# A change to a kernel

A Trainium2 kernel in Tile. Each change is traced through the code before it is run; then its result is given, and at the end why.

## The inputs

From the reference program:

~~~python
kernel_name = 'mk_conv_attn_hybrid_d2_conv_nchw256_68f6f3'
~~~

The reference program's inputs, by name, type and shape:

~~~text
x: float32 [2, 256, 64, 64]
L0_conv_W_in: float32 [256, 512]
L0_conv_conv_w: float32 [256, 4]
L0_conv_conv_b: float32 [256]
L0_conv_W_x: float32 [256, 48]
L0_conv_W_dt: float32 [16, 256]
L0_conv_b_dt: float32 [256]
L0_conv_A_log: float32 [256, 16]
L0_conv_D: float32 [256]
L0_conv_W_out: float32 [256, 256]
L1_attn_ln_gamma: float32 [256]
L1_attn_ln_beta: float32 [256]
L1_attn_f_in_proj_w: float32 [1024, 256]
L1_attn_f_conv_w: float32 [512, 1, 4]
L1_attn_f_conv_b: float32 [512]
L1_attn_f_x_proj_w: float32 [48, 512]
L1_attn_f_dt_proj_w: float32 [512, 16]
L1_attn_f_dt_proj_b: float32 [512]
L1_attn_f_A_log: float32 [512, 16]
L1_attn_f_D: float32 [512]
L1_attn_f_out_proj_w: float32 [256, 512]
L1_attn_b_in_proj_w: float32 [1024, 256]
L1_attn_b_conv_w: float32 [512, 1, 4]
L1_attn_b_conv_b: float32 [512]
L1_attn_b_x_proj_w: float32 [48, 512]
L1_attn_b_dt_proj_w: float32 [512, 16]
L1_attn_b_dt_proj_b: float32 [512]
L1_attn_b_A_log: float32 [512, 16]
L1_attn_b_D: float32 [512]
L1_attn_b_out_proj_w: float32 [256, 512]
L1_ffn_Wr: float32 [256, 8]
L1_ffn_br: float32 [8]
L1_ffn_W1: float32 [8, 256, 256]
L1_ffn_b1: float32 [8, 256]
L1_ffn_g1: float32 [8, 256]
L1_ffn_be1: float32 [8, 256]
L1_ffn_m1: float32 [8, 256]
L1_ffn_v1: float32 [8, 256]
L1_ffn_W2: float32 [8, 256, 256]
L1_ffn_b2: float32 [8, 256]
L1_ffn_g2: float32 [8, 256]
L1_ffn_be2: float32 [8, 256]
L1_ffn_m2: float32 [8, 256]
L1_ffn_v2: float32 [8, 256]
L1_ffn_Wo: float32 [8, 256, 256]
L1_ffn_bo: float32 [8, 256]
~~~

## The kernel

This version passes the check below. Parts that the changes do not touch are left out, as marked.

~~~python
from contextlib import ExitStack
import concourse.bass as bass
import concourse.tile as tile
from concourse import mybir
from concourse.masks import make_identity
from concourse._compat import with_exitstack
F32 = mybir.dt.float32
AF = mybir.ActivationFunctionType
ALU = mybir.AluOpType
AX = mybir.AxisListType
P = 128
NB, C, L = 2, 256, 4096
KC = C // P
T = 512
NCH = L // T
NS = 16
DTR = 16
XC = 64
QN = 8
SG = 4
CG = P // SG
POOL_C = (0, 2, 5)
POOL_HALF = (4, 0)
SUMS = {(0, 0): (-1,), (2, 0): (0, 1), (4, 0): (2, 3), (6, 0): (4,), (7, 0): (5, 6)}
POOL_AT = {0: "b3", 1: "c0 b4", 2: "b5", 3: "c2 b6", 4: "b7", 5: "h4 b8", 6: "c5 b9", 7: "b10"}
HUGE = 1e37
TILES = [(r, col, (col - r) % 2) for r, col in ((0, 0), (1, 1), (0, 1), (1, 0))]
SLOTS = {
    2: dict(xs=(-23, -22), conv=(-20,), dbc=-16, dt=(-14, -13), z=(-10, -9), out=(7, 8)),
    4: dict(
        xs=(-31, -30, -24, -23), conv=(-26, -21), dbc=-17, dt=(-15, -13, -11, -9), z=(-6, -5, -3, -2),
# ... lines 32 to 37 stand in the diff
ACT_ROOM, ACT_BEHIND = 2.6, 1.2
V_CW, V_CB, V_DB, V_D, V_A = 0, 4, 5, 6, 7
NV = V_A + NS
M_B, M_G, M_BE, M_M, M_V = range(5)
class Scan:
    def __init__(self, params, din, batch, layer, flip):
        self.params, self.din, self.nj = params, din, din // P
        self.batch, self.layer, self.flip = batch, layer, flip
    def cols(self, c):
        c = NCH - 1 - c if self.flip else c
        return slice(c * T, (c + 1) * T)
class Slots:
    QUEUES = ("sp", "pe", "act", "dve0", "dve", "pool", "pe2")
    def __init__(self):
        self.at = {}
        self.products, self.acts, self.banks = {}, {}, []
    def count(self, slot, products=0, acts=0, banks=()):
        self.products[slot] = self.products.get(slot, 0) + products
        self.acts[slot + 1] = self.acts.get(slot + 1, 0) + acts
        self.banks.extend((slot, slot + n, 1) for n in banks)
    def put(self, slot, queue, fn):
        self.at.setdefault((slot, queue), []).append(fn)
# ... lines 60 to 63 left out
        for slot in range(first, end):
# ... lines 65 to 67 left out
def hybrid_kernel(ctx: ExitStack, tc: tile.TileContext, a: dict, out: bass.AP):
    nc = tc.nc
    PSUM = bass.MemoryType.PSUM
    DRAM = bass.MemoryType.DRAM
    const = ctx.enter_context(tc.tile_pool(name="const", bufs=1))
    drp = ctx.enter_context(tc.tile_pool(name="drp", bufs=1, space=DRAM))
    ident = const.tile([P, P], F32, name="ident")
    make_identity(nc, ident)
    columns = const.tile([P, 6], F32, name="columns")
    one_col, eps3, eps5, eps10, huge, mean_col = (columns[:, k : k + 1] for k in range(6))
    for column, value in (
        (one_col, 1.0), (eps3, 1e-3), (eps5, 1e-5), (eps10, 1e-10), (huge, HUGE), (mean_col, 1.0 / C),
# ... lines 80 to 95 left out
    t_dram = [drp.tile([P, KC, L], F32, name=f"t_dram{b}") for b in range(NB)]
    n2_dram = [drp.tile([P, NCH, KC, T], F32, name=f"n2_dram{b}") for b in range(NB)]
    nf_dram = [drp.tile([P, NCH, KC, T], F32, name=f"nf_dram{b}") for b in range(NB)]
    sc = const.tile([P, 2, E, KC], F32, name="sc")
    of = const.tile([P, 2, E, KC], F32, name="of")
    wr = const.tile([P, KC, E], F32, name="wr")
    br = const.tile([P, E], F32, name="br")
    early, u_dram, featured = {}, {}, set()
    def rsqrt(dst, src, eps, scale=1.0):
        nc.scalar.activation(dst, src, AF.Ln, bias=eps, scale=scale)
        nc.scalar.activation(dst, dst, AF.Exp, scale=-0.5)
    def over_channels(t):
        return t.rearrange("p (o t) -> p o t", o=1).to_broadcast([P, KC, T])
    with ExitStack() as st:
        wp = st.enter_context(tc.tile_pool(name="wp", bufs=1))
        wk = st.enter_context(tc.tile_pool(name="wk", bufs=1))
        bcp = st.enter_context(tc.tile_pool(name="bcp", bufs=4))
        bcd = st.enter_context(tc.tile_pool(name="bcd", bufs=2, space=DRAM))
        bqp = st.enter_context(tc.tile_pool(name="bqp", bufs=6))
        ps_y = st.enter_context(tc.tile_pool(name="ps_y", bufs=1, space=PSUM))
        ps_d = st.enter_context(tc.tile_pool(name="ps_d", bufs=2, space=PSUM))
        psp = st.enter_context(tc.tile_pool(name="psp", bufs=3, space=PSUM))
        lngb = const.tile([P, 2, KC], F32, name="lngb")
        nc.sync.dma_start(lngb, a["ln_gb"])
        one_row = const.tile([P, 1], F32, name="one_row")
        nc.sync.dma_start(one_row, a["one_row"])
        stack = const.tile([P, CG], F32, name="stack")
        nc.vector.tensor_reduce(
            stack, ident.rearrange("p (c s) -> p c s", s=SG), AX.X, ALU.add
        )
        half = const.tile([P, P // 2], F32, name="half")
        nc.vector.tensor_reduce(half, ident.rearrange("p (s c) -> p c s", s=2), AX.X, ALU.add)
        nc.vector.tensor_scalar(half, half, 0.5, None, ALU.mult)
        sl = Slots()
# ... lines 130 to 151 stand in the diff
                w["out"] = wp.tile([P, nj, C], F32, tag="w_out", name=f"w_out_{tag}")
                nc.sync.dma_start(w["out"], job.params["W_out"].rearrange("(j p) n -> p j n", p=P))
            def small():
# ... lines 155 to 160 stand in the diff
                    nc.scalar.mul(
                        w["conv"][:, j, k, :], half, w["vec"][:, j, V_CW + k : V_CW + k + 1]
                    )
            def diagonal(j):
                if j == 0:
                    job.diagonal = wp.tile([P, nj, P], F32, tag="w_d", name=f"w_d_{tag}")
                nc.scalar.mul(
                    job.diagonal[:, j, :].rearrange("p (q c) -> p q c", q=SG),
                    ident.rearrange("p (c q) -> p q c", q=SG), w["vec"][:, j, V_D : V_D + 1],
                )
# ... lines 171 to 188 stand in the diff
            return st6
        def group_norm(st6, jobs_of, tag):
            mv = wk.tile([P, KC, 2], F32, tag="mv", name=f"mv_{tag}")
            for k in range(KC):
                nc.vector.bn_aggr(mv[:, k, :], st6[:, k, :, :].rearrange("p c s -> p (c s)"))
            mean, var = mv[:, :, 0], mv[:, :, 1]
            g16 = wk.tile([P, T], F32, tag="th", name=f"g16_{tag}", bufs=3)
            g16, blk8 = g16[:, : P // 8], g16[:, P : 2 * P]
            nc.vector.tensor_reduce(g16, ident.rearrange("p (g k) -> p g k", k=8), AX.X, ALU.add)
            nc.vector.tensor_scalar(
                blk8.rearrange("p (g k) -> p g k", k=8),
                g16.rearrange("p (g o) -> p g o", o=1).to_broadcast([P, P // 8, 8]),
                1.0 / 8, None, ALU.mult,
            )
            ps = psp.tile([P, T], F32, tag="ps", name=f"gm_{tag}")
            nc.tensor.matmul(ps[:, :KC], blk8, mean, start=True, stop=True)
            dm = wk.tile([P, KC], F32, tag="dm", name=f"dm_{tag}")
            nc.vector.tensor_tensor(dm, mean, ps[:, :KC], ALU.subtract)
            nc.vector.tensor_tensor(dm, dm, dm, ALU.mult)
            nc.vector.tensor_tensor(dm, dm, var, ALU.add)
            nc.tensor.matmul(ps[:, KC : 2 * KC], blk8, dm, start=True, stop=True)
            gs = wp.tile([P, KC], F32, tag="gn_s", name=f"gn_s_{tag}", bufs=2)
            rsqrt(gs, ps[:, KC : 2 * KC], eps5)
            gb = wp.tile([P, KC], F32, tag="gn_b", name=f"gn_b_{tag}", bufs=2)
            nc.vector.scalar_tensor_tensor(gb, ps[:, :KC], -1.0, gs, ALU.mult, ALU.mult)
            jobs_of.gs, jobs_of.gb = gs, gb
        l0 = dict(W_in=a["l0_W_in"], W_x=a["l0_W_x"], W_dt=a["l0_W_dt"], W_out=a["l0_W_out"], vec=a["l0_vec"], bias=a["l0_bias"])
        lf, lb = (
            {k: a[f"{d}_{k}"] for k in ("W_in", "W_x", "W_dt", "W_out", "vec", "bias")} for d in "fb"
        )
        kinds = [(l0, 256, 0, False), (lf, 512, 1, False), (lb, 512, 1, True)]
        jobs = [Scan(p, d, b, layer, flip) for b in range(NB) for p, d, layer, flip in kinds]
        steps = [(job, c) for job in jobs for c in range(NCH)]
        starts = [sum(8 * job.nj for job, _ in steps[:i]) for i in range(len(steps) + 1)]
        cks = [{} for _ in steps]
        tags = [f"{n}_{c}" for n in range(len(jobs)) for c in range(NCH)]
        def norm(i):
# ... lines 226 to 231 stand in the diff
                def load():
                    alloc()
                    nc.sync.dma_start(ck["nx"], n2_dram[b][:, NCH - 1 - c, :, :])
                sl.put(s0 - 44, "sp", load)
                return
            def load_x():
                ck["x"] = wk.tile([P, KC, T], F32, tag="x", name=f"x_{tag}")
                src = t_dram[b] if job.layer else a["x"][b].rearrange("(k p) l -> p k l", p=P)
                nc.sync.dma_start(ck["x"], src[:, :, s])
            if job.layer == 0:
                def scale():
                    alloc()
                    for k in range(KC):
                        nc.scalar.activation(
                            ck["nx"][:, k, :], ck["x"][:, k, :], AF.Identity,
                            bias=job.gb[:, k : k + 1], scale=job.gs[:, k : k + 1],
                        )
                sl.put(s0 - 32, "sp", load_x)
                sl.put(s0 - 25, "act", scale)
                return
            def mean():
                ck["ps"] = psp.tile([P, T], F32, tag="ps", name=f"mean_{tag}")
# ... lines 254 to 257 left out
            def centre():
                ck["cen"] = wk.tile([P, KC, T], F32, tag="cen", name=f"cen_{tag}")
                nc.vector.tensor_tensor(ck["cen"], ck["x"], over_channels(ck["ps"]), ALU.subtract)
            def square():
                alloc()
                nc.scalar.activation(ck["nx"], ck["cen"], AF.Square)
            def variance():
                ck["var"] = psp.tile([P, T], F32, tag="ps", name=f"var_{tag}")
                for k in range(KC):
                    nc.tensor.matmul(
                        ck["var"], mean_w, ck["nx"][:, k, :], start=(k == 0), stop=(k == KC - 1)
                    )
            def roots():
                ck["r1"] = psp.tile([P, T], F32, tag="ps", name=f"r1_{tag}")
                rsqrt(ck["r1"], ck["var"], eps5)
                rsqrt(ck["var"], ck["var"], eps10, scale=1.0 + 1e-5)
            def divide():
                nc.vector.tensor_tensor(ck["nx"], ck["cen"], over_channels(ck["r1"]), ALU.mult)
                nc.vector.tensor_tensor(ck["cen"], ck["cen"], over_channels(ck["var"]), ALU.mult)
            def add():
                nc.gpsimd.tensor_tensor(ck["x"], ck["x"], ck["nx"], ALU.add)
            def affine():
                for k in range(KC):
                    nc.scalar.activation(
                        ck["nx"][:, k, :], ck["cen"][:, k, :], AF.Identity,
                        bias=lngb[:, 1, k : k + 1], scale=lngb[:, 0, k : k + 1],
                    )
# ... lines 285 to 293 stand in the diff
            s0 += 6 if c == 0 else 0
            sl.count(s0 - 44, 2, 0, (1,))
            sl.count(s0 - 43, 0, 1)
            sl.count(s0 - 41, 2, 4, (2,))
            sl.count(s0 - 40, 0, 0, (1,))
            sl.count(s0 - (36 if c else 39), 0, 2.3)
        def in_proj(job, ck, half, j, name):
            ps = psp.tile([P, T], F32, tag="ps", name=name)
# ... lines 302 to 314 stand in the diff
                    ps[0] = in_proj(job, ck, 0, j, f"xs_{tag}_{j}")
                def act():
                    pair = slice(j // 2 * 2, j // 2 * 2 + 2)
                    if j % 2 == 0:
                        ck["xs", j // 2] = wk.tile([P, 2, T + 3], F32, tag="xs", name=f"xs_{tag}_{j}")
                        nc.scalar.copy(ck["xs", j // 2][:, :, 0:3], job.kept[:, pair, :])
                    nc.scalar.copy(ck["xs", j // 2][:, j % 2, 3:], ps[0])
                    if j % 2:
                        nc.scalar.copy(job.kept[:, pair, :], ck["xs", j // 2][:, :, T:])
                return (0, "pe", pe), (1, "act", act)
            def conv(jp):
                v, th = {}, {}
                def pe():
                    for r in range(2):
                        v[r] = psp.tile([P, T], F32, tag="ps", name=f"conv_{tag}_{jp}{r}")
                    for k in range(5):
# ... lines 331 to 337 stand in the diff
                def act(r):
                    j = 2 * jp + r
                    th[r] = wk.tile([P, T], F32, tag="th", name=f"thx_{tag}_{j}", bufs=3)
# ... lines 341 to 349 stand in the diff
                    (2, "dve0", lambda: dve(0)), (3, "dve0", lambda: dve(1)),
                )
            def x_proj():
                v = {}
                def pe():
# ... lines 355 to 366 stand in the diff
                return (0, "pe", pe), (1, "act", act)
            def softplus(j):
                v = {}
# ... lines 370 to 376 stand in the diff
                    nc.scalar.activation(v["dt"], v["ps"], AF.Abs)
                    nc.scalar.activation(v["dt"], v["dt"], AF.Exp, scale=-1.0)
                    nc.scalar.activation(v["dt"], v["dt"], AF.Ln, bias=one_col)
                def dve():
                    nc.vector.scalar_tensor_tensor(v["dt"], v["ps"], 0.0, v["dt"], ALU.max, ALU.add)
                def pool():
# ... lines 383 to 390 stand in the diff
                    (0, "pe", pe), (1, "act", act), (2, "dve", dve), (2, "pool", pool),
                    (3, "sp", lambda: store("dt")), (4, "sp", lambda: store("xdt")),
                )
            def gate(j):
                v = {}
                def pe():
                    v["ps"] = in_proj(job, ck, 1, j, f"z_{tag}_{j}")
                def act():
# ... lines 399 to 407 stand in the diff
                for d, queue, fn in work:
# ... lines 409 to 415 stand in the diff
                put(at["dt"][j], softplus(j))
                sl.count(s0 + at["dt"][j], 1, 3, (2,))
                sl.count(s0 + at["z"][j], 2, 1, (2,))
            for jp in range(nj // 2):
                put(at["conv"][jp], conv(jp))
                sl.count(s0 + at["conv"][jp], 5, 1, (1, 2))
# ... lines 422 to 428 stand in the diff
        quads = [
            (i, jp, n) for i, (job, _) in enumerate(steps) for jp in range(job.nj // 2) for n in range(QN)
        ]
        nq = len(quads)
        bq, da, y = {}, {}, {}
        pending, wanted = [], []
        def at(g):
            i, jp, n = quads[g]
            return i, 2 * jp + n // SG, n % SG
        def load_states(i, h, sg):
            t = bcp.tile([P, T], F32, tag=f"bc{h}", name=f"bc{h}_{tags[i]}_{sg}", bufs=4)
            src = cks[i]["bc"][h, sg * SG : (sg + 1) * SG, :]
# ... lines 441 to 443 left out
            cks[i]["bc", h, sg] = t
        def load_rep(i, key, j):
            t = wk.tile([P, SG, T], F32, tag=f"r{key}", name=f"r{key}_{tags[i]}_{j}", bufs=2)
            src = cks[i]["rep", key, j].rearrange("(c o q) t -> c o (q t)", o=1, q=SG)
# ... lines 448 to 450 left out
            cks[i]["r" + key, j] = t
            if key == "dt":
# ... lines 453 to 457 left out
        def emit_cut(i, j):
            t, job = cks[i]["rdt", j], steps[i][0]
            a0 = cks[i]["a0", j] = wk.tile([P, 2, SG], F32, tag="a0", name=f"a0_{tags[i]}_{j}", bufs=2)
            for k in range(2):
                q = 2 * k + 1
                nc.scalar.activation(
                    a0[:, k, :], job.w["a"][:, j, q * SG : (q + 1) * SG], AF.Exp, scale=t[:, q, 0:1]
                )
            nc.scalar.activation(t[:, 1::2, 0], t[:, 1::2, 0], AF.Identity, scale=0.0, bias=huge)
        def load_later(i):
            for sg, (b, c) in enumerate(((-12, -6), (-10, -2), (-8, -2), (-6, 0))):
                pending.append((starts[i] + b, ("bc",), lambda sg=sg: load_states(i, 0, sg), i))
                pending.append((starts[i] + c, ("bc",), lambda sg=sg: load_states(i, 1, sg), i))
            for j in range(steps[i][0].nj):
                for key, off in (("xdt", (-10, -12)[j % 2]), ("dt", -9)):
                    pending.append(
                        (starts[i] + 8 * j + off, ("rep", key, j), lambda j=j, key=key: load_rep(i, key, j), i)
                    )
            pending.sort(key=lambda p: p[0])
# ... lines 477 to 481 left out
        def want_b(*gs):
            wanted.extend(g for g in gs if g < nq)
            while wanted:
                i, j, sg = at(wanted[0])
                if ("bc", 0, sg) not in cks[i] or ("rxdt", j) not in cks[i]:
# ... lines 487 to 490 left out
        def emit_b(g):
# ... lines 492 to 494 left out
            nc.gpsimd.tensor_tensor(bq[g], ck["rxdt", j], over_groups(ck["bc", 0, sg]), ALU.mult)
        def emit_decay(g, h):
# ... lines 497 to 500 left out
            da[g, h] = ps_d.tile([P, 2, T], F32, tag="da", name=f"da_{g}_{h}")
            for k in range(2):
                q = 2 * h + k
                nc.scalar.activation(
                    da[g, h][:, k, :], cks[i]["rdt", j][:, q, :], AF.Exp,
                    scale=steps[i][0].w["a"][:, j, q * SG + sg : q * SG + sg + 1],
                )
        def emit_join(g, h):
# ... lines 509 to 511 left out
            if c:
                nc.scalar.activation(
                    bq[g][:, q, 0:1], job.h[:, j, sg, q : q + 1], AF.Identity,
                    scale=cks[i]["a0", j][:, h, sg : sg + 1], bias=bq[g][:, q, 0:1],
# ... lines 516 to 519 left out
        def emit_scan(g, h):
# ... lines 521 to 524 left out
            nc.vector.tensor_tensor_scan(
                b if on_pool(g, h) else d, d, b,
                job.h[:, j, sg, 2 * h : 2 * h + 1] if c else 0.0, ALU.mult, ALU.add,
            )
        def emit_times_c(g, h):
            i, j, sg = at(g)
            d, two = da[g, h], slice(2 * h, 2 * h + 2)
            nc.vector.tensor_tensor(
                bq[g][:, two, :], d,
                cks[i]["bc", 1, sg].rearrange("p (o t) -> p o t", o=1).to_broadcast([P, 2, T]), ALU.mult,
            )
        def emit_carry(g, h):
            i, j, sg = at(g)
            d, two = da.pop((g, h)), slice(2 * h, 2 * h + 2)
            if not on_pool(g, h):
                nc.scalar.copy(steps[i][0].h[:, j, sg, two], d[:, :, T - 1])
        def emit_times_c_quad(g, groups=SG):
# ... lines 542 to 544 left out
            nc.gpsimd.tensor_tensor(
                b, b,
                cks[i]["bc", 1, sg].rearrange("p (o t) -> p o t", o=1).to_broadcast([P, groups, T]), ALU.mult,
# ... lines 548 to 555 left out
        def emit_skip(i, j):
            y[i, j] = ps_y.tile([P, T], F32, tag="y", name=f"y_{i}_{j}")
            nc.tensor.matmul(
                y[i, j], steps[i][0].diagonal[:, j, :], cks[i]["xc", j], start=True, stop=False
            )
        def emit_gate(i, j):
            sz = cks[i]["sz", j]
            nc.vector.scalar_tensor_tensor(sz, y.pop((i, j)), 0.5, sz, ALU.mult, ALU.mult)
# ... lines 564 to 574 left out
                v[m] = psp.tile([P, T], F32, tag="ps", name=f"o_{tag}_{m}")
# ... lines 576 to 593 left out
        def features(b, c, v, s0):
            featured.add((b, c))
            def mean():
                v["ps"] = psp.tile([P, T], F32, tag="ps", name=f"fmean_{b}{c}")
# ... lines 598 to 608 left out
            def variance():
# ... lines 610 to 614 left out
            def divide():
# ... lines 616 to 626 left out
        def scales():
            v, s0 = {}, starts[2]
            def load():
                v["bn"] = wk.tile([P, T], F32, tag="th", name="bn", bufs=3)
# ... lines 631 to 636 left out
            def shift():
                bn = v["bn"]
                nc.vector.tensor_tensor(sc, sc, bn[:, :, M_G], ALU.mult)
                nc.vector.tensor_tensor(of, bn[:, :, M_B], bn[:, :, M_M], ALU.subtract)
                nc.vector.tensor_tensor(of, of, sc, ALU.mult)
                nc.vector.tensor_tensor(of, of, bn[:, :, M_BE], ALU.add)
                nc.vector.tensor_scalar(wr, wr, 1.0 / NB, None, ALU.mult)
            sl.put(s0 - 17, "sp", load)
            sl.put(s0 - 12, "act", lambda: rsqrt(sc, v["bn"][:, :, M_V], eps3))
            sl.put(s0 - 11, "dve", shift)
        def experts():
            last = 2 * nq + 15
            banks = sorted(sl.banks, key=lambda r: r[0])
# ... lines 650 to 656 left out
            def sums_in(slot):
                n, h = divmod(slot % 16, 2)
                return 1.25 * len(SUMS.get((n, h), ())) + (1 if (n, h) in ((2, 0), (6, 0)) else 0)
# ... lines 660 to 662 left out
            def follows(l):
# ... lines 664 to 669 left out
                elif k:
# ... lines 671 to 673 left out
                if any(n >= len(times[w]) for w, n, _ in waits):
                    return None
                return max([todo[k][0] + 3] + [times[w][n] + d for w, n, d in waits])
            for slot in range(last):
                behind = max(0.0, behind) + sl.products.get(slot, 0) + sums_in(slot) - PE_ROOM
                act_behind = max(0.0, act_behind) + sl.acts.get(slot + 1, 0) - ACT_ROOM
                for l in (2, 1, 1, 0, 0):
                    at = follows(l)
                    if at is None or slot < at:
# ... lines 683 to 694 left out
        def emit_experts(put):
            ew, before = {}, {}
            def layer(x, dst, l, m, e, key):
                def pe():
                    ps = key["ps", l, m] = psp.tile([P, T], F32, tag="ps", name=f"e{l}{m}_{key['tag']}")
                    for k in range(KC):
                        nc.tensor.matmul(
                            ps, ew[l][:, k, m * P : (m + 1) * P], key[x][:, k, :],
                            start=(k == 0), stop=(k == KC - 1),
                        )
                def act():
                    if dst not in key:
                        key[dst] = wk.tile([P, KC, T], F32, tag=f"e{dst}", name=f"e{dst}_{key['tag']}")
                    if l == 2:
                        nc.scalar.copy(key[dst][:, m, :], key["ps", l, m])
                    else:
                        nc.scalar.activation(
                            key[dst][:, m, :], key["ps", l, m], AF.Relu,
                            bias=of[:, l, e, m : m + 1], scale=sc[:, l, e, m : m + 1],
                        )
                return pe, act
            def load_w(l, e, tag):
                ew[l] = wk.tile([P, KC, C], F32, tag=f"ew{l}", name=f"ew{l}_{tag}")
                nc.sync.dma_start(ew[l], a[("W1", "W2", "Wo")[l]][e].rearrange("(k p) n -> p k n", p=P))
            n = {}
            def load_n(b, c):
                n[b, c] = wk.tile([P, KC, T], F32, tag="en", name=f"en_{b}{c}")
                nc.sync.dma_start(n[b, c], nf_dram[b][:, c, :, :])
            def store(b, c, e, key, by):
                u = u_dram[b, c, e] = drp.tile([P, KC, T], F32, name=f"u_{b}{c}{e}")
                by.dma_start(u, key["u"])
            for b, c, e, times in put:
                key = {"tag": f"{b}{c}_{e}"}
                early[b, c] = e + 1
                if e == 0:
                    at = max(before.get(0, 0) + 3, min(r[0] for r in ready if r[1:] == (b, c)))
                    sl.put(at, "sp", lambda b=b, c=c: load_n(b, c))
                sl.put(times[0], "pe2", lambda b=b, c=c, key=key: key.update(n=n[b, c]))
                for l, (x, dst) in enumerate((("n", "h1"), ("h1", "h2"), ("h2", "u"))):
                    at = before.get(l, times[0] - 6) + 3
                    sl.put(at, "sp", lambda l=l, e=e, key=key: load_w(l, e, key["tag"]))
                    for m in range(KC):
                        slot = before[l] = times[l * KC + m]
                        pe, act = layer(x, dst, l, m, e, key)
# ... lines 739 to 741 left out
                queue = "pool" if times[-1] + 3 > 2 * nq - 8 else "sp"
                sl.put(times[-1] + 3, queue, lambda b=b, c=c, e=e, key=key, by=by: store(b, c, e, key, by))
        ready = []
        st6 = stats_of(0)
        for q in range(4):
# ... lines 747 to 749 left out
            )
            for k in range(KC):
                for h in range(2):
                    nc.vector.bn_stats(st6[:, k, 2 * q + h, :], t[:, k, h, :])
        group_norm(st6, jobs[0], "0")
        for i in range(len(steps)):
            norm(i)
            prepare(i)
            load_later(i)
            finish(i)
        scales()
        experts()
        st6 = stats_of(1)
# ... lines 763 to 769 stand in the diff
            def stat():
                for k in range(KC):
                    nc.vector.bn_stats(st6[:, k, n, :], v["x"][:, k, :])
# ... lines 773 to 780 stand in the diff
        emit_decay(0, 0)
        in_order()
        done = []
        for g in range(nq):
            i, jp, n = quads[g]
            for h in range(2):
                slot = 2 * g + h
                sl.run(slot, "sp")
                flush(slot)
                if (n, h) in ((2, 0), (6, 0)):
                    emit_skip(i, 2 * jp + n // SG)
                sl.run(slot, "pe")
                for m in SUMS.get((n, h), ()):
# ... lines 794 to 809 left out
                if h == 0:
                    for what in POOL_AT.get(n, "").split():
# ... lines 812 to 814 left out
                        elif what[0] == "h":
# ... lines 816 to 822 left out
        emit_gate(i, steps[i][0].nj - 1)
        sl.run_all(2 * nq, 2 * nq + 24)
        assert not sl.at
    with ExitStack() as st:
# ... lines 827 to 832 left out
        first = {(b, i): early.get((b, i), 0) for b in range(NB) for i in range(NCH)}
        rest, whole = [], []
        for i in range(NCH - 1, -1, -1):
            (whole if all(first[b, i] == E for b in range(NB)) else rest).append(i)
        rest.sort(key=lambda i: sum(first[b, i] for b in range(NB)))
        def load_n(i):
            if (0, i) in n:
                return
            for b in range(NB):
# ... lines 842 to 847 left out
        def layer_norm(i):
            for b in range(NB):
# ... lines 850 to 852 left out
                mean = psp.tile([P, T], F32, tag="ps", name=f"mean_m{i}{b}")
# ... lines 854 to 858 left out
                var = psp.tile([P, T], F32, tag="ps", name=f"var_m{i}{b}")
# ... lines 860 to 863 left out
                nc.vector.tensor_tensor(v, v, over_channels(r), ALU.mult)
        def both(i):
            n["sum", i] = mk.tile([P, KC, T], F32, tag="nm", name=f"nm_{i}", bufs=1)
            nc.gpsimd.tensor_tensor(n["sum", i], n[0, i], n[1, i], ALU.add)
        def logits(i):
            lt = psp.tile([P, q, E], F32, tag="ps", name=f"lt_{i}")
# ... lines 870 to 876 left out
            nc.vector.tensor_tensor(
                w, lt, br.rearrange("p (o e) -> p o e", o=1).to_broadcast([P, q, E]), ALU.add
# ... lines 879 to 886 left out
            nc.vector.tensor_reduce(sm, w, AX.X, ALU.add)
            nc.vector.reciprocal(sm, sm)
            nc.vector.tensor_tensor(w, w, over_experts(sm), ALU.mult)
        def spread(i):
            pt = psp.tile([P, T], F32, tag="ps", name=f"wt_{i}")
# ... lines 892 to 895 left out
            w_dram = drp.tile([E, T], F32, name=f"w_dram{i}")
# ... lines 897 to 903 left out
        def load_x(i):
            for b in range(NB):
                x[b, i] = mk.tile([P, KC, T], F32, tag="x", name=f"x_{i}{b}", bufs=6)
                nc.sync.dma_start(x[b, i], t_dram[b][:, :, i * T : (i + 1) * T])
        def bias(i):
            bi = mk.tile([P, KC, T], F32, tag="bi", name=f"bi_{i}", bufs=1)
            for m in range(KC):
                ps = psp.tile([P, T], F32, tag="ps", name=f"bi_{i}_{m}")
                nc.tensor.matmul(ps, bo[:, m * P : (m + 1) * P], wts[i], start=True, stop=True)
                nc.scalar.copy(bi[:, m, :], ps)
            for b in range(NB):
                nc.gpsimd.tensor_tensor(x[b, i], x[b, i], bi, ALU.add)
# ... lines 916 to 933 left out
        order = sorted(range(E), key=lambda e: e < first[NB - 1, rest[0]])
        def load_w(name, e):
            we[name, e] = mw.tile([P, KC, C], F32, name=f"{name}_{e}")
            nc.sync.dma_start(we[name, e], a[name][e].rearrange("(k p) n -> p k n", p=P))
        def layer(x, l, e, tag):
            h = mk.tile([P, KC, T], F32, tag=f"h{l}", name=f"h{l}_{tag}", bufs=2 + 2 * l)
            for m in range(KC):
                ps = psp.tile([P, T], F32, tag="ps", name=f"hp{l}_{tag}_{m}")
# ... lines 942 to 946 left out
                nc.scalar.activation(
                    h[:, m, :], ps, AF.Relu,
                    bias=of[:, l, e, m : m + 1], scale=sc[:, l, e, m : m + 1],
                )
            return h
        def weigh(b, i, e, h):
            nc.vector.tensor_tensor(h, h, over_channels(wb[i][:, e, :]), ALU.mult)
        def last_layer(b, i, e, h):
# ... lines 955 to 963 left out
            if ends:
                nc.vector.tensor_tensor(x[b, i], y[b, i], x[b, i], ALU.add)
                store(b, i)
        pairs = [
            (b, i, e) for i in rest
            for e in (order if i == rest[0] else range(E)) for b in range(NB) if e >= first[b, i]
        ]
        side = {i: [] for i in rest}
        for at, i in enumerate(rest):
# ... lines 973 to 977 left out
            ahead = []
            for j in whole[at : at + 1] + after:
                ahead += routes(j)
            every = max(1, len(now) // max(1, len(ahead)))
            while now or ahead:
                work += ahead[:1] + now[:every]
                ahead, now = ahead[1:], now[every:]
# ... lines 985 to 996 left out
        waiting = []
        done = {i: 0 for i in rest}
        count = {i: sum(p[1] == i for p in pairs) for i in rest}
        for at, (b, i, e) in enumerate(pairs):
# ... lines 1001 to 1003 left out
            h = layer(n[b, i], 0, e, f"{i}_{e}_{b}")
            h = layer(h, 1, e, f"{i}_{e}_{b}")
            if at == 0:
                logits(i)
            elif at == 1:
                spread(i)
            for p in {0: [], 1: [], 2: waiting[:1], 3: waiting[1:]}.get(at, waiting[-1:]):
# ... lines 1011 to 1024 left out
def kernel(**inputs):
# ... lines 1026 to 1029 left out
    def parts(v):
        v = v.reshape(-1, P, *v.shape[1:])
        return np.ascontiguousarray(np.swapaxes(v, 0, 1))
    def tiled(din):
        o = np.empty(din, np.int64)
        for jp in range(din // (2 * P)):
            for r, col, j in TILES:
                at, of = (2 * jp + r) * P + 64 * col, (2 * jp + j) * P + 64 * r
                o[at : at + 64] = np.arange(of, of + 64)
        return o
    def summed(din):
        return tiled(din).reshape(-1, CG, SG).swapaxes(1, 2).reshape(-1)
    def z_last(w):
        din = w.shape[1] // 2
        return np.concatenate([w[:, :din], w[:, din:][:, summed(din)]], axis=1)
    def vec(conv_w, conv_b, dt_b, D, A_log):
        o = tiled(len(D))
        conv_b, dt_b, D, A_log = conv_b[o], dt_b[o], D[o], A_log[summed(len(D))]
        cols = [conv_w.reshape(-1, 4), conv_b[:, None], dt_b[:, None], D[:, None]]
        nj = A_log.shape[0] // P
        decay = A_log.reshape(nj, SG, CG, NS // SG, SG).transpose(2, 4, 0, 1, 3).reshape(P, nj, NS)
        return np.concatenate([parts(np.concatenate(cols, axis=1)), decay], axis=2)
    def x_cols(w):
        w = w[tiled(w.shape[0])]
        o = np.zeros((w.shape[0], XC), w.dtype)
        o[:, :DTR] = w[:, :DTR]
        o[:, DTR + 1 : DTR + 1 + 2 * NS] = w[:, DTR:]
        return o
    def dt_rows(w, b):
        w, b = w[:, tiled(w.shape[1])], b[tiled(w.shape[1])]
        o = np.zeros((XC, w.shape[1]), w.dtype)
        o[:DTR] = w
        o[DTR] = b
        return o
    arrays = {"x": g["x"].reshape(NB, C, L)}
    def bias_row(b):
        o = np.zeros((P, len(b) // P, P // 2), b.dtype)
        o[:: P // 2] = b.reshape(-1, 2, P // 2).transpose(1, 0, 2)
        return o
    arrays["one_row"] = np.zeros((P, 1), np.float32)
    arrays["one_row"][DTR] = 1.0
    l0 = {k[8:]: v for k, v in g.items() if k.startswith("L0_conv_")}
    arrays["l0_W_in"] = z_last(l0["W_in"])
    arrays["l0_W_out"] = l0["W_out"][summed(l0["W_out"].shape[0])]
    arrays["l0_W_x"] = x_cols(l0["W_x"])
    arrays["l0_W_dt"] = dt_rows(l0["W_dt"], l0["b_dt"])
    arrays["l0_bias"] = bias_row(l0["conv_b"])
    arrays["l0_vec"] = vec(l0["conv_w"], l0["conv_b"], l0["b_dt"], l0["D"], l0["A_log"])
    for d in "fb":
        l1 = {k[10:]: v for k, v in g.items() if k.startswith(f"L1_attn_{d}_")}
        arrays[f"{d}_W_in"] = z_last(l1["in_proj_w"].T)
        arrays[f"{d}_W_x"] = x_cols(l1["x_proj_w"].T)
        arrays[f"{d}_W_dt"] = dt_rows(l1["dt_proj_w"].T, l1["dt_proj_b"])
        arrays[f"{d}_W_out"] = l1["out_proj_w"].T[summed(l1["out_proj_w"].shape[1])]
        arrays[f"{d}_bias"] = bias_row(l1["conv_b"])
        arrays[f"{d}_vec"] = vec(l1["conv_w"], l1["conv_b"], l1["dt_proj_b"], l1["D"], l1["A_log"])
    arrays["ln_gb"] = np.stack(
# ... lines 1087 to 1089 left out
    for k in ("Wr", "W1", "W2", "Wo", "bo"):
        arrays[k] = ffn[k]
    arrays["br"] = ffn["br"].reshape(1, E)
    bn = np.stack([np.stack([ffn[f"{n}{l}"] for n in ("b", "g", "be", "m", "v")]) for l in (1, 2)])
    arrays["bn"] = bn.reshape(2, 5, E, KC, P).transpose(4, 0, 1, 2, 3)
    arrays = {f"in_{k}": np.ascontiguousarray(v) for k, v in arrays.items()}
    nc = bacc.Bacc("TRN2", target_bir_lowering=False, num_devices=1)
    aps = {
        k[3:]: nc.dram_tensor(k, v.shape, mybir.dt.from_np(v.dtype), kind="ExternalInput").ap()
        for k, v in arrays.items()
    }
    out = nc.dram_tensor("out_0", (NB, C, L), F32, kind="ExternalOutput").ap()
    with tile.TileContext(nc) as tc:
        hybrid_kernel(tc, aps, out)
    r = run_bass_kernel_spmd(nc, [arrays], core_ids=[0])
    return r.results[0]["out_0"].reshape(g["x"].shape)
~~~

## The check

Each version is built for the chip and then run in the instruction-level simulator with its race detector on. The run must end, and the outputs must be finite and agree with the reference within bounds. A version can fail by a data race, a semaphore race, a deadlock, NaN or inf, wrong values, a read of memory that it has not written, or a refusal by the build. The simulator fills memory that was never written with NaN and refuses most reads of bytes that still belong to an earlier tile. Tile gives a tile its slot at its first write; tiles of one tag take their slots in the order in which the code first writes them, while other ready work may be reordered; a deadlock over slots is found when the kernel is built.

## Change 1, to the kernel above

~~~diff
--- before.py
+++ after.py
@@ -32,6 +32,9 @@
         out=(16, 18),
     ),
 }
+AHEAD = 3
+AHEAD_SLOTS = dict(x=-7, scale=-5, xs=(-1, 0), conv=(2,), dbc=10, dt=(14, 22), z=(-4, 12))
+NARROW_W = {"w_in0": "ew0", "w_in1": "ew1", "w_conv": "eh2"}
 FIRST = -60
 E = 8
 PE_ROOM, PE_BEHIND = 3.8, 2.5
@@ -130,22 +133,31 @@
         def load_weights(job, tag, s0):
             nj, w = job.nj, {}
             job.w = w
+            job.matrices = jobs[0].w if job is jobs[AHEAD] else w
+            def weight(key, home, shape, name):
+                if job.layer:
+                    w[key] = wp.tile(shape, F32, tag=home, name=f"{name}_{tag}")
+                elif key == "dt":
+                    w[key] = w["x_dt"][: shape[0], nj * XC : nj * XC + shape[1]]
+                elif key == "x":
+                    w["x_dt"] = wk.tile([P, KC * C], F32, tag="ew2", name=f"{name}_{tag}")
+                    w[key] = w["x_dt"][:, : nj * XC].rearrange("p (j n) -> p j n", j=nj)
+                else:
+                    w[key] = wk.tile(shape, F32, tag=NARROW_W[home], name=f"{name}_{tag}")
             def load_small():
                 w["vec"] = wp.tile([P, nj, NV], F32, tag="vec", name=f"vec_{tag}", bufs=2)
                 nc.sync.dma_start(w["vec"], job.params["vec"])
             def load_conv():
-                w["conv"] = wp.tile([P, nj, 5, P // 2], F32, tag="w_conv", name=f"w_conv_{tag}")
+                weight("conv", "w_conv", [P, nj, 5, P // 2], "w_conv")
                 nc.sync.dma_start(w["conv"][:, :, 4, :], job.params["bias"])
             def load_x():
-                w["x"] = wp.tile([P, nj, XC], F32, tag="w_x", name=f"w_x_{tag}")
+                weight("x", "w_x", [P, nj, XC], "w_x")
                 nc.sync.dma_start(w["x"], job.params["W_x"].rearrange("(j p) n -> p j n", p=P))
             def load_dt():
-                w["dt"] = wp.tile([XC, job.din], F32, tag="w_dt", name=f"w_dt_{tag}")
+                weight("dt", "w_dt", [XC, job.din], "w_dt")
                 nc.sync.dma_start(w["dt"], job.params["W_dt"])
             def load_in(half):
-                w["in", half] = wp.tile(
-                    [P, KC, job.din], F32, tag=f"w_in{half}", name=f"w_in{half}_{tag}"
-                )
+                weight(("in", half), f"w_in{half}", [P, KC, job.din], f"w_in{half}")
                 src = job.params["W_in"].rearrange("(k p) n -> p k n", p=P)
                 nc.sync.dma_start(w["in", half], src[:, :, half * job.din : (half + 1) * job.din])
             def load_out():
@@ -155,6 +167,7 @@
                 w["a"] = wp.tile([P, nj, NS], F32, tag="w_a", name=f"w_a_{tag}", bufs=2)
                 nc.scalar.activation(w["a"], w["vec"][:, :, V_A:], AF.Exp)
                 nc.scalar.mul(w["a"], w["a"], -1.0)
+            def halve():
                 nc.scalar.mul(w["conv"][:, :, 4, :], w["conv"][:, :, 4, :], 0.5)
             def taps(j):
                 for k in range(4):
@@ -171,18 +184,24 @@
             for j in range(nj):
                 sl.put(s0 + 8 * j - 2, "act", lambda j=j: diagonal(j))
             sl.put(s0 - 39, "sp", load_small)
+            sl.put(s0 - 31, "act", small)
+            sl.put(s0 + 19, "sp", load_out)
+            if job is jobs[AHEAD]:
+                return
             sl.put(s0 - 34, "sp", load_conv)
             sl.put(s0 - 30, "sp", load_x)
             sl.put(s0 - 26, "sp", load_dt)
             sl.put(s0 - 36, "sp", lambda: load_in(0))
             sl.put(s0 - 24, "sp", lambda: load_in(1))
-            sl.put(s0 - 31, "act", small)
+            sl.put(s0 - 31, "act", halve)
             for j in range(nj):
                 sl.put(s0 - 31 + j, "act", lambda j=j: taps(j))
-            sl.put(s0 + 19, "sp", load_out)
         def start_job(job, tag):
             job.h = wp.tile([P, job.nj, SG, SG], F32, tag="h_state", name=f"h_state_{tag}", bufs=2)
-            job.kept = wp.tile([P, job.nj, 3], F32, tag="kept", name=f"kept_{tag}")
+            if job is not jobs[AHEAD]:
+                keep(job, "kept", tag)
+        def keep(job, home, tag):
+            job.kept = wp.tile([P, job.nj, 3], F32, tag=home, name=f"kept_{tag}")
             nc.vector.memset(job.kept, 0.0)
         def stats_of(b):
             st6 = wp.tile([P, KC, NCH, nc.vector.BN_STATS_DIM], F32, tag="st6", name=f"st6_{b}")
@@ -226,6 +245,8 @@
             (job, c), ck, tag, s0 = steps[i], cks[i], tags[i], starts[i]
             s = job.cols(c)
             b = job.batch
+            if job is jobs[AHEAD]:
+                return
             def alloc():
                 ck["nx"] = wk.tile([P, KC, T], F32, tag="nx", name=f"nx_{tag}", bufs=2)
             if job.flip:
@@ -285,9 +306,10 @@
             def store():
                 nc.sync.dma_start(n2_dram[b][:, c, :, :], ck["nx"])
                 nc.sync.dma_start(t_dram[b][:, :, s], ck["x"])
+            late = 1 if NCH < i < 2 * NCH else 0
             for d, queue, fn in (
                 (-48, "sp", load_x), (-44, "pe", mean), (-43, "dve", centre), (-42, "act", square),
-                (-41, "pe", variance), (-40, "act", roots), (-39, "dve", divide), (-39, "pool", add),
+                (late - 41, "pe", variance), (late - 40, "act", roots), (late - 39, "dve", divide), (late - 39, "pool", add),
                 (-35 if c else -38, "act", affine), (-34, "sp", store),
             ):
                 sl.put(s0 + d + (6 if c == 0 else 0), queue, fn)
@@ -302,13 +324,42 @@
             for k in range(KC):
                 rhs = ck["nx"][:, k, ::-1] if job.flip else ck["nx"][:, k, :]
                 nc.tensor.matmul(
-                    ps, job.w["in", half][:, k, j * P : (j + 1) * P], rhs,
+                    ps, job.matrices["in", half][:, k, j * P : (j + 1) * P], rhs,
                     start=(k == 0), stop=(k == KC - 1),
                 )
             return ps
         def prepare(i):
             (job, c), ck, tag, s0 = steps[i], cks[i], tags[i], starts[i]
             nj, at = job.nj, SLOTS[job.nj]
+            if NCH < i <= 2 * NCH + 1:
+                at = dict(at, xs=(-31, -29, -24, -23), log=-18)
+            ahead = job is jobs[AHEAD]
+            def of_chunk(key, j, bufs, home):
+                if not ahead:
+                    ck[key, j] = wk.tile([P, T], F32, tag=key, name=f"{key}_{tag}_{j}", bufs=bufs)
+                else:
+                    if j == 0:
+                        ck[key] = wk.tile([P, KC, T], F32, tag=home, name=f"{key}_{tag}")
+                    ck[key, j] = ck[key][:, j, :]
+                return ck[key, j]
+            def stored(key):
+                ck[key, "d"] = drp.tile([P, KC, T], F32, name=f"{key}d_{tag}")
+                nc.sync.dma_start(ck[key, "d"], ck[key])
+            def loaded(key, j, bufs):
+                ck[key, j] = wk.tile([P, T], F32, tag=key, name=f"{key}_{tag}_{j}", bufs=bufs)
+                nc.sync.dma_start(ck[key, j], ck[key, "d"][:, j, :])
+            def scaled():
+                ck["nx"] = wk.tile([P, KC, T], F32, tag="en", name=f"nx_{tag}")
+                for k in range(KC):
+                    nc.scalar.activation(
+                        ck["nx"][:, k, :], ck["x"][:, k, :], AF.Identity,
+                        bias=job.gb[:, k : k + 1], scale=job.gs[:, k : k + 1],
+                    )
+            def load_x():
+                ck["x"] = wk.tile([P, KC, T], F32, tag="eh1", name=f"x_{tag}")
+                nc.sync.dma_start(
+                    ck["x"], a["x"][job.batch].rearrange("(k p) l -> p k l", p=P)[:, :, job.cols(c)]
+                )
             def xs(j):
                 ps = {}
                 def pe():
@@ -331,7 +382,7 @@
                         for r, col, j in TILES:
                             rows = slice(64 * r, 64 * r + 64)
                             nc.tensor.matmul(
-                                v[r][64 * col : 64 * col + 64, :], job.w["conv"][rows, 2 * jp + j, k, :],
+                                v[r][64 * col : 64 * col + 64, :], job.matrices["conv"][rows, 2 * jp + j, k, :],
                                 ck["xs", jp][rows, j, k : k + T] if k < 4 else one_col[rows, :].to_broadcast([P // 2, T]),
                                 start=(k == 0), stop=(k == 4),
                             )
@@ -341,9 +392,8 @@
                     nc.scalar.activation(th[r], v[r], AF.Tanh)
                 def dve(r):
                     j = 2 * jp + r
-                    ck["xc", j] = wk.tile([P, T], F32, tag="xc", name=f"xc_{tag}_{j}", bufs=6)
                     nc.vector.scalar_tensor_tensor(
-                        ck["xc", j], th[r], 1.0, v[r], ALU.add, ALU.mult
+                        of_chunk("xc", j, 6, "eh1"), th[r], 1.0, v[r], ALU.add, ALU.mult
                     )
                 return (
                     (0, "pe", pe), (1, "act", lambda: act(0)), (2, "act", lambda: act(1)),
@@ -355,12 +405,15 @@
                     v["ps"] = psp.tile([P, T], F32, tag="ps", name=f"dbc_{tag}")
                     for j in range(nj):
                         nc.tensor.matmul(
-                            v["ps"][:XC], job.w["x"][:, j, :], ck["xc", j], start=(j == 0), stop=(j == nj - 1)
+                            v["ps"][:XC], job.matrices["x"][:, j, :], ck["xc", j], start=(j == 0), stop=(j == nj - 1)
                         )
                 def act():
                     ck["dbc"] = wk.tile([XC, T], F32, tag="dbc", name=f"dbc_{tag}")
                     nc.scalar.activation(ck["dbc"], v["ps"][:XC], AF.Identity, bias=one_row[:XC])
-                    ck["bc"] = bcd.tile([2, NS, T], F32, tag="bc", name=f"bcd_{tag}")
+                    ck["bc"] = (
+                        drp.tile([2, NS, T], F32, name=f"bcd_{tag}") if ahead
+                        else bcd.tile([2, NS, T], F32, tag="bc", name=f"bcd_{tag}")
+                    )
                     nc.sync.dma_start(
                         ck["bc"].rearrange("h s t -> (h s) t"), ck["dbc"][DTR + 1 : DTR + 1 + 2 * NS, :]
                     )
@@ -370,7 +423,7 @@
                 def pe():
                     v["ps"] = psp.tile([P, T], F32, tag="ps", name=f"dt_{tag}_{j}")
                     nc.tensor.matmul(
-                        v["ps"], job.w["dt"][:, j * P : (j + 1) * P], ck["dbc"], start=True, stop=True
+                        v["ps"], job.matrices["dt"][:, j * P : (j + 1) * P], ck["dbc"], start=True, stop=True
                     )
                 def act():
                     v["dt"] = wk.tile([P, T], F32, tag="th", name=f"sp_{tag}_{j}", bufs=3)
@@ -383,8 +436,9 @@
                     v["xdt"] = wk.tile([P, T], F32, tag="xdt", name=f"xdt_{tag}_{j}", bufs=2)
                     nc.gpsimd.tensor_tensor(v["xdt"], v["dt"], ck["xc", j], ALU.mult)
                 def store(key):
-                    d = ck["rep", key, j] = bcd.tile(
-                        [P, T], F32, tag=f"{key}{j}", name=f"{key}d_{tag}_{j}"
+                    d = ck["rep", key, j] = (
+                        drp.tile([P, T], F32, name=f"{key}d_{tag}_{j}") if ahead
+                        else bcd.tile([P, T], F32, tag=f"{key}{j}", name=f"{key}d_{tag}_{j}")
                     )
                     nc.sync.dma_start(d, v[key])
                 return (
@@ -399,9 +453,8 @@
                     v["th"] = wk.tile([P, T], F32, tag="th", name=f"thz_{tag}_{j}", bufs=3)
                     nc.scalar.activation(v["th"], v["ps"], AF.Tanh, scale=0.5)
                 def dve():
-                    ck["sz", j] = wk.tile([P, T], F32, tag="sz", name=f"sz_{tag}_{j}", bufs=8)
                     nc.vector.scalar_tensor_tensor(
-                        ck["sz", j], v["th"], 1.0, v["ps"], ALU.add, ALU.mult
+                        of_chunk("sz", j, 8, "eu"), v["th"], 1.0, v["ps"], ALU.add, ALU.mult
                     )
                 return (0, "pe", pe), (1, "act", act), (2, "dve", dve)
             def put(slot, work):
@@ -409,7 +462,17 @@
                     sl.put(s0 + slot + d, queue, fn)
             if c == 0:
                 load_weights(job, tag, s0)
-                sl.put(s0 + at["xs"][0], "act", lambda: start_job(job, tag))
+                sl.put(s0 + SLOTS[nj]["xs"][0], "act", lambda: start_job(job, tag))
+            if ahead:
+                for j in range(nj):
+                    sl.put(s0 + 8 * j - 10, "sp", lambda j=j: loaded("xc", j, 6))
+                    sl.put(s0 + 8 * j - 4, "sp", lambda j=j: loaded("sz", j, 8))
+                at, s0 = AHEAD_SLOTS, starts[NCH + 1 + c]
+                if c == 0:
+                    sl.put(s0 + at["xs"][0], "act", lambda: keep(job, "kept_ahead", tag))
+                put(at["x"], [(0, "sp", load_x), (at["scale"] - at["x"], "act", scaled)])
+                put(at["conv"][0] + 5, [(0, "sp", lambda: stored("xc"))])
+                put(at["z"][-1] + 4, [(0, "sp", lambda: stored("sz"))])
             for j in range(nj):
                 put(at["xs"][j], xs(j))
                 sl.count(s0 + at["xs"][j], 2, 1, (1,))
@@ -422,7 +485,7 @@
                 sl.count(s0 + at["conv"][jp] + 1, 0, 1)
             put(at["dbc"], x_proj())
             sl.count(s0 + at["dbc"], nj, 1, (1,))
-            for slot, table in ((at["dt"][0], "natural_log_exp_and_others"), (at["z"][0], "exp_and_others")):
+            for slot, table in () if ahead else ((at.get("log", at["dt"][0]), "natural_log_exp_and_others"), (at["z"][0], "exp_and_others")):
                 put(slot, [(0, "act", lambda table=table: nc.scalar.preload_act_table_set(table))])
             for j in range(nj):
                 put(at["z"][j], gate(j))
@@ -763,7 +826,7 @@
         def chunk_stats(n, s0):
             v = {}
             def load():
-                v["x"] = wk.tile([P, KC, T], F32, tag="x", name=f"xst_{n}")
+                v["x"] = wk.tile([P, KC, T], F32, tag="eu", name=f"xst_{n}")
                 nc.sync.dma_start(
                     v["x"], a["x"][1].rearrange("(k p) l -> p k l", p=P)[:, :, n * T : (n + 1) * T]
                 )
@@ -773,8 +836,8 @@
             sl.put(s0, "sp", load)
             sl.put(s0 + 4, "dve", stat)
         for n in range(NCH):
-            chunk_stats(n, starts[2 * NCH + n // 2] + 16 * (n % 2))
-        sl.put(starts[2 * NCH + 5], "dve", lambda: group_norm(st6, jobs[len(jobs) // NB], "1"))
+            chunk_stats(n, 14 * n + 3)
+        sl.put(starts[NCH] - 11, "dve", lambda: group_norm(st6, jobs[AHEAD], "1"))
         sl.run_all(FIRST, 0)
         flush(0)
         want_b(0, 1, 2)
~~~

### Trace

1. The hunks, in order.
- Constants: `AHEAD = 3`, `AHEAD_SLOTS`, `NARROW_W`. Job 3 (layer 0 of batch 1) gets its own slot table.
- `load_weights`: layer-0 matrices move from `wp` to `wk` tags `ew0`, `ew1`, `ew2`, `eh2`; job 3 reads `jobs[0].w` through `job.matrices`.
- `small` is split with `halve`; job 3 skips the matrix loads.
- `start_job`/`keep`: `job.kept` of job 3 under tag `kept_ahead`.
- `norm`: early return for job 3; `late` shifts variance, roots, divide and add by one for i = 9 to 15.
- `prepare`: `xs` and `log` slots change for i = 9 to 17; `of_chunk`, `stored`, `scaled`, `load_x` use `eh1`, `en`, `eu`.
- `conv`, `x_proj`, `softplus`, `gate`: `job.matrices`, DRAM tiles from `drp` when ahead, chunk tiles from `of_chunk`.
- End of `prepare`: `s0 = starts[NCH + 1 + c]` for ahead steps.
- `chunk_stats` moves to tag `eu` at slots 14n+3; `group_norm` moves to `starts[NCH] - 11`.

2. Slot numbers. A step takes 8·nj slots: 16 for job 0, 32 for jobs 1 and 2. So `starts[8]` = 128, `starts[9]` = 160, `starts[10]` = 192, `starts[16]` = 384, `starts[24]` = 640. Ahead chunk c runs around `starts[9 + c]`: 160 for c = 0, 384 for c = 7.

3. Weights. Does job 3 find its matrices? `prepare(0)` sets `jobs[0].w` before `prepare(24)` binds `job.matrices = jobs[0].w`, and the dict is filled from slot -36 on. `w["x_dt"]` has 512 columns; `x` takes 0 to 127 and `dt` takes 128 to 383 on 64 partitions. It is created in `load_x` at -30, before `load_dt` at -26. The conv tile is 2·5·64 = 640 floats against 1024 for an expert tile in `eh2`. Last reads: `conv` at 386, `dt` at 406, `z` at 396. An expert needs the features of step 16, whose last gate cannot precede slot 416, so its weight load at `times[0] - 3` is at 413 or later. This closes.

4. Stats and group norm. `chunk_stats` loads into `eu` at 3, 17, ..., 101 and reads 4 slots later, so each read precedes the next load. `group_norm` is at 117; `gs` is first read by `scaled` at 160 - 5 = 155. Ordered by the tile accesses.

5. `eh1`, `en`, `eu` in chunk 0. `x` is loaded at 153 and read at 155; `xc` is written in `eh1` at 164 and 165 and stored at 167; its last reader is the Pool multiply at 182 + 2 = 184. The next `x` is loaded at 185, after that read. `nx` in `en` is written at 155 and last read at 172; the next is at 187. `sz` in `eu` is written at 158 and 174, stored at 176, and the next write is at 190. `loaded("xc", ...)` replaces the names only from 630 on, after the DRAM stores. All three close.

6. `xs` tag, one buffer. Ahead xs for chunk 0: PE 159 and 160, ACT copies 160 and 161, `conv` reads at 162. The main step 10 has xs at 192 - 31 = 161, with its ACT copy at 162; the main loop runs "pe" before "act" in a slot, so the ahead reader is emitted first. `kept` is zeroed at 159, before the copy at 160. Closes.

7. PSUM tag `ps`, three buffers. Can `var` and `r1` strangle each other? If two other `ps` tiles are first written between them and are still held, `r1` would need the slot of `var`, which it reads. With `late`, step 11 (`starts` 224) has variance at 224 - 40 = 184 and roots at 185. Main dt of step 10 is at 183, z at 186, ahead dt at 182; nothing falls between among the printed slots. Closes.

8. `dbc` tag. The line is `ck["dbc"] = wk.tile([XC, T], F32, tag="dbc", name=f"dbc_{tag}")`, and `wk` has `bufs=1`, so one slot serves both the main and the ahead steps. Are the two lives disjoint?
- Ahead chunk 0, s0 = 160, `dbc=10`, `dt=(14, 22)`: the `x_proj` matmul is at 170, `dbc` is written by ACT at 171, and it is read by the `softplus` matmuls `job.matrices["dt"][...], ck["dbc"]` at 174 (j = 0) and 182 (j = 1).
- Main step 10, s0 = 192, `dbc=-17`, `dt=(-15, -13, -11, -9)`: matmul at 175, `dbc` written by ACT at 176, read at 177, 179, 181, 183. The `dict(at, xs=..., log=-18)` override leaves `dbc` and `dt` as they were.
The lives are 171–182 and 176–183: they overlap.

9. Can the scheduler get out by running the ahead matmul of 182 early? The main `dbc` write of 176 must wait for the ahead tile's release, which needs the matmul of 182. That matmul makes the first write of its own `ps` tile: `v["ps"] = psp.tile([P, T], F32, tag="ps", name=f"dt_{tag}_{j}")`. Tiles of tag `ps` get their first write in code order, so the main dt tiles of 177, 179 and 181 come before it. Their first writes are matmuls whose operand is the main `dbc`. The cycle is: main `dbc` write (176) → release of ahead `dbc` → matmul 182 → `ps` first written after the tiles of 177, 179, 181 → matmul 177 → main `dbc` write (176). Nothing breaks it: a second buffer would be needed, and no `bufs` is given on that tile.

10. Does it repeat or depend on timing? The middle chunk c = 3 (s0 = 256) has ahead `dbc` 267 to 278, main step 13 (s0 = 288) 272 to 279: the same overlap. For c = 7 (s0 = 384): 395 to 406 against step 17 (s0 = 416) 400 to 407. It is a static cycle on every schedule, already present at c = 0.

11. Other tags. `th` (three buffers) and `xdt` (two): the tiles that `conv`, `softplus` and `gate` put there are held only until their own DVE, Pool and store accesses, which need no later tile of the same tag. New operands are legal: DVE and ACT read PSUM, the Pool multiply reads only SBUF. `kept_ahead` is 24 bytes per partition before padding; the other new homes are existing tags.

12. Weighing. Weights, chunk tiles and `xs` rotation close. The `dbc` tag with one buffer is taken by the main step while the ahead step still has a read to come, and the PSUM tile order puts that read behind matmuls that need the main `dbc`. This is certain on every schedule and is met while the build allots slots, before any value is computed. The forecast is a deadlock over slots found at the build.

Verdict before the run: it deadlocks (chance of passing: 5 in 100).

### Result

The version deadlocked.

~~~text
DeadlockException: Deadlock detected!
Tile dbc_1_2_3822 (needed by I-3823, InstActivation from kernel.py::412) is waiting for a slot of tag 'dbc' of pool 'wk' (bufs=1); all of that tag's slots are held by dbc_3_0_3717.
If the tiles on a line above must be live at the same time, raise bufs= for their tag or give some of them another tag.
  line 1165, in kernel: with tile.TileContext(nc) as tc:
~~~

## Trying a fix

Steps 8 to 10 found this: `dbc_1_2` is main step 10's tile, written at 176; the sole slot belongs to `dbc_3_0`, read until 182 because of `dt=(14, 22)`. A repair must put both reads before the main `x_proj` at 175, which needs no second buffer.

~~~diff
--- before.py
+++ after.py
@@ -34,5 +34,5 @@
 }
 AHEAD = 3
-AHEAD_SLOTS = dict(x=-7, scale=-5, xs=(-1, 0), conv=(2,), dbc=10, dt=(14, 22), z=(-4, 12))
+AHEAD_SLOTS = dict(x=-7, scale=-5, xs=(-1, 0), conv=(2,), dbc=10, dt=(13, 14), z=(-4, 12))
 NARROW_W = {"w_in0": "ew0", "w_in1": "ew1", "w_conv": "eh2"}
 FIRST = -60
~~~

For chunk 0 the ahead reads of `dbc` fall at 173 and 174, and the main write stays at 176; every ahead chunk keeps those distances. Both `ps` tiles now precede the main ones at 175 and 177, so the cycle is gone. No memory is added. The ends of `conv` and `gate` crowd the three `ps` and `th` buffers, but each release needs no later tile. Left-out uses and faults hidden by the first remain the risk. Chance of passing: 70 in 100.

The patched version passed the check.

The run confirms that the retimed reads let the build finish and the outputs pass; the patched version was not run on a chip. It cures the fault, keeps the early work whole, and gives up only the eight-slot spacing between the two ahead `softplus` parts. "A repair must put both reads before the main `x_proj`" is too strong: another home for the ahead tile would also end the wait. No second place to mend showed.

## Why change 1 failed

The rule is the stated one that tiles of one tag are first written in code order: a read that still holds the only slot may not itself queue, through a second tag, behind work that needs the waiting tile. The message does not print the `ps` links, so that part rests on the code. Before the change the one `dbc` slot was safe, since each life ended before the next step's write (step 7: 97 to 99; step 8: 112 to 119).

On a chip. The build stops while the instructions are being ordered, so no program exists and nothing reaches a chip.

The trace in hindsight. The forecast was right. Steps 8 and 9 decided it: the overlapping lives, then the cycle through the `ps` order. The run of the patched version, which moves both ahead reads before the main write, agrees with them but does not test the `ps` links alone. Step 9's "a second buffer would be needed" is too strong, since new slot numbers were enough. Two side details are inexact and change nothing: step 1 says that job 3 skips the matrix loads, but `load_out` is put before the return, so job 3 still loads its own `W_out`; step 3 has the dict filled from slot -36, but `load_small` puts `vec` in it at -39. The overlaps of step 10 for c = 3 and c = 7 hold. Step 3's bound on when experts can begin, and step 7's claim about neighbours of `var` and `r1`, rest partly on left-out lines.

To carry over. When work is moved into the slots of another stream that shares a one-buffer tag, set each tile's first write and last read beside the other stream's, and check whether the last read must wait, for a tile of another tag or for anything else, behind work that needs the waiting tile.
